# A change to a kernel

A Trainium2 kernel in raw Bass. Each change is traced through the code before it is run; then its result is given, and at the end why.

## The inputs

From the reference program:

~~~python
kernel_name = 'mk_conv_attn_hybrid_d2_conv_nhwc128_r2_5cfb89'
~~~

The reference program's inputs, by name, type and shape:

~~~text
x: float32 [2, 32, 32, 64]
L0_conv_norm1_g: float32 [64]
L0_conv_norm1_b: float32 [64]
L0_conv_qkv_w: float32 [64, 192]
L0_conv_qkv_b: float32 [192]
L0_conv_rpb: float32 [4, 13, 13]
L0_conv_proj_w: float32 [64, 64]
L0_conv_proj_b: float32 [64]
L0_conv_norm2_g: float32 [64]
L0_conv_norm2_b: float32 [64]
L0_conv_fc1_w: float32 [64, 256]
L0_conv_fc1_b: float32 [256]
L0_conv_fc2_w: float32 [256, 64]
L0_conv_fc2_b: float32 [64]
L1_attn_Wq: float32 [64, 512]
L1_attn_Wk: float32 [64, 512]
L1_attn_Wv: float32 [64, 512]
L1_attn_Wu: float32 [512, 64]
L1_attn_bu: float32 [64]
L1_ffn_ffn_w1: float32 [33, 19, 64, 256]
L1_ffn_ffn_b1: float32 [33, 19, 256]
L1_ffn_ffn_w2: float32 [33, 19, 256, 64]
L1_ffn_ffn_b2: float32 [33, 19, 64]
L1_ffn_wq: float32 [33, 19, 64, 64]
L1_ffn_wk: float32 [33, 19, 64, 64]
L1_ffn_wv: float32 [33, 19, 64, 64]
L1_ffn_wo: float32 [33, 19, 64, 64]
L1_ffn_attn_mask: bool [33, 19]
L1_ffn_ffn_mask: bool [33, 19]
~~~

## The kernel

This version passes the check below. Parts that the changes do not touch are left out, as marked.

~~~python
from contextlib import ExitStack
import numpy as np
import concourse.bass as bass
from concourse import mybir
F32 = mybir.dt.float32
F16 = mybir.dt.float16
I32 = mybir.dt.int32
U8 = mybir.dt.uint8
ALU = mybir.AluOpType
ACT = mybir.ActivationFunctionType
AX = mybir.AxisListType
P = 128
B, HH, WW, C = 2, 32, 32, 64
TOK = HH * WW
NT = TOK // P
BLK = 512
NB = TOK // BLK
EPS = 1e-5
NEG = -1e30
NH0, WIN = 4, 7
# ... lines 21 to 24 left out
NTILE = B * NT
UN0 = NTILE * NH0
NH1 = 8
NPAIR = NH1 // 2
QT = BLK // P
NG = B * NPAIR * NB
UNITS = NG * NT
# ... lines 32 to 35 left out
LN = 6
# ... lines 37 to 44 left out
def key_chunks(t):
    first, rows, kind = window_keys(t)
    at, n = first * WW, rows * WW
    out = []
    while n > 0:
# ... lines 50 to 52 left out
        at, n = at + k, n - k
    return out
VTILES = [(WW + P * j, min(P, TOK - WW - P * j)) for j in range(NT)] + [(0, P), (P, 3 * WW)]
LAG_SUM, LAG_DRAIN, LAG_PROJ, LAG_WEIGH = 6, 7, 8, 9
# ... lines 57 to 60 left out
AHEAD, LAG_VAL = 11, 2
Y_PHASE, PIECE_PHASE, SHIFT_PHASE = 2, 4, 6
def build(nc, a, out):
    ctx = ExitStack()
    with ctx:
        def sb(name, shape, dt=F32):
            return ctx.enter_context(nc.sbuf_tensor(name, shape, dt))
        def sem(name):
            return ctx.enter_context(nc.semaphore(name))
        PS = ctx.enter_context(nc.psum_tensor("PS", [P, 8, 512], F32))
# ... lines 71 to 88 left out
        fb1 = sb("fb1", [P, 2])
# ... lines 90 to 95 left out
        mix = sb("mix", [P, NPAIR, 2, C])
        wqk = sb("wqk", [P, 2, NH1, 2, C], F16)
        xall = sb("xall", [P, B * NT, C])
# ... lines 99 to 113 left out
        most = sb("most", [P, 2, QT, 2, 2])
# ... lines 115 to 161 left out
        G0 = [part_of_PT(2, TOK), prob[:, 0:2, :]]
        xT = part_of_PT(B, TOK)[0:C + 1]
        V0 = part_of_PT(B, NT + 2, NH0, 32)
        wT = part_of_PT(3, NPAIR, 2, C)
# ... lines 166 to 176 left out
        consts_made = sem("consts_made")
# ... lines 178 to 187 left out
        def core(name):
            return {k: sem(f"{name}_{k}") for k in
                    ("scored", "biased", "maxed", "exped", "inverted", "scaled", "lo_turned", "hi_turned",
                     "lo_drained", "hi_drained", "out_summed", "out_drained", "y_filled", "y_drained")}
        c0 = core("nat")
        side_filled = sem("side_filled")
        side_drained = {"act": sem("side_drained_by_scalar"), "dve": sem("side_drained_by_vector")}
# ... lines 195 to 198 left out
        biased = sem("nat_residual_biased")
        summed = sem("nat_heads_summed")
        attended = sem("nat_residual_made")
        c1 = {k: sem(f"glob_{k}") for k in
              ("tried", "tried_max", "scored", "exped", "out_summed", "out_drained", "y_filled", "y_drained")}
        most_joined = sem("glob_most_joined")
# ... lines 205 to 210 stand in the diff
        piece_filled = sem("glob_piece_filled")
        piece_high = sem("glob_piece_high_made")
        piece_drained = sem("glob_piece_drained")
        weighed = sem("glob_weighed")
# ... lines 215 to 242 left out
        def plan(img, what, banks, who):
            for n, bank in enumerate(banks):
                SIDE.append(((what, img, n), bank, who[n]))
        for img in range(B):
            plan(img, "x", ((0, 1), (2, 3))[img], ("act", "dve"))
            plan(img, "q", (2, 3), ("dve", "dve"))
            plan(img, "k", ((0, 1), (2, 3))[img], ("dve", "dve"))
            plan(img, "v", (2, 3), ("dve", "dve"))
        plan(0, "wT", (2, 3, 2), ("dve",) * 3)
# ... lines 252 to 259 stand in the diff
        split = [key for key, _, _ in SIDE if key[0] in "qka"]
        def side_bank(key):
            return PS[:, SIDE[order[key]][1], :]
        def side_wait(e, key):
            n = order[key]
            who = SIDE[n][2]
# ... lines 266 to 277 stand in the diff
            nf = e.alloc_register("fed")
            nu = e.alloc_register("updates")
            for r in (na, nf, nu):
                e.reg_mov(r, 0)
# ... lines 282 to 322 left out
                r = start - i + WIN - 1
                part = slice(WW * di, WW * (di + 1))
                emit(di, copy(tabs[kind][part, :, start - first:start - first + WIN, :], toff[:, :, r:r + WIN, :], *args))
        def group(g):
# ... lines 327 to 333 stand in the diff
            return PS[:, 6 + (g + 1) % 2, :]
# ... lines 335 to 342 stand in the diff
            bu, bg = base(n), base(ngroups)
            def score(u):
                g, lane, qt = u // GRP, u % 2, (u % GRP) // 2
# ... lines 346 to 348 left out
                for part in range(2):
                    for j in range(NB):
                        mm = pe.matmul(scores2[u % 2][:, j * BLK:(j + 1) * BLK], qS[:, part, lane, q0:q0 + P],
                                       kS[:, lane, j * BLK:(j + 1) * BLK], start=(part == 0), stop=(part == 1))
                mm.then_inc(s["scored"], 1)
            def turn(u):
                pe.wait_ge(s["scaled"], bu + (u + 1))
                for half, bank, filled, drained in ((0, LO, "lo_turned", "lo_drained"),
# ... lines 357 to 363 left out
                    tr.then_inc(s[filled], 1)
# ... lines 365 to 393 left out
        def _(pe):
            def fill(key, mms):
                n = order[key]
                before = [m for m in range(n) if SIDE[m][1] == SIDE[n][1]]
                if before:
                    side_wait(pe, SIDE[before[-1]][0])
                mms(side_bank(key)).then_inc(side_filled, 1)
            def turn_norm(what, img, k, twice=False, blocks=range(NB)):
                pe.wait_ge(normed, k)
                for blk in blocks:
                    def tr(bank):
                        for j in range(QT):
                            t = blk * QT + j
                            n, src = (P, V[:, img * NT + t, :]) if twice else (C, xn[:, (k - 1) % 2, t, :])
                            m = pe.transpose(bank[0:n, j * P:(j + 1) * P], src, ident[:, :])
                        return m
                    fill((what, img, blk), tr)
            def queries_keys(what, img):
                w = wqk0[:, "qk".index(what)].rearrange("c h l d -> c (h l d)")
                for blk in range(NB):
                    if what == "q":
                        side_wait(pe, ("x", img, blk))
                    fill((what, img, blk), lambda bank: pe.matmul(
                        bank, w, xT[:, img, blk * BLK:(blk + 1) * BLK],
                        start=True, stop=True))
            def value_tiles(img):
                for n, tiles in enumerate((range(NT), range(NT, NT + 2))):
                    def go(bank):
                        for m, j in enumerate(tiles):
                            t0, k = VTILES[j]
                            mm = pe.matmul(bank[0:k, m * C:(m + 1) * C], xT[:, img, t0:t0 + k], wqkv[:, 2, :],
# ... lines 425 to 434 stand in the diff
                def go(bank):
                    for t in tiles:
                        for half in range(2):
                            mm = pe.matmul(bank[:, t * C:(t + 1) * C], G0[img][:, half, t * P:(t + 1) * P],
                                           fc2[:, half, :], start=(half == 0), stop=(half == 1))
# ... lines 440 to 445 stand in the diff
                    go(side_bank(("mlp", img, 0)))
            def turn_weights(n):
                def go(bank):
                    for pair in range(NPAIR):
                        m = pe.transpose(bank[:, pair * P:(pair + 1) * P],
                                         w1[:, n, 2 * pair:2 * pair + 2, :].rearrange("p h c -> p (h c)"), ident[:, :])
                    return m
                fill(("wT", 0, n), go)
            def mix_weights(lane):
                rows = slice(C * lane, C * lane + C)
                for n in range(2):
                    side_wait(pe, ("wT", 0, n))
                def go(bank):
                    for pair in range(NPAIR):
                        m = pe.matmul(bank[:, pair * C:(pair + 1) * C],
                                      wT[rows, 0, pair].rearrange("p a c -> p (a c)"), wT[rows, 1, pair, 0, :],
                                      start=True, stop=True)
                    return m
                fill(("mix", 0, lane), go)
            def fold_values():
                side_wait(pe, ("wT", 0, 2))
                def go(bank):
                    for pair in range(NPAIR):
                        for lane in range(2):
                            rows = slice(C * lane, C * lane + C)
                            m = pe.matmul(bank[rows, pair * C:(pair + 1) * C], wT[rows, 2, pair, 0, :],
                                          wu0[rows, pair, :], start=True, stop=True)
                    return m
                fill(("wu", 0, 0), go)
# ... lines 475 to 496 left out
            def nat_score(u):
                T, h = u // NH0, u % NH0
                img, t = T // NT, T % NT
                first, rows, kind = window_keys(t)
                if u >= 2:
                    pe.wait_ge(c0["biased"], u - 1)
                if u == UN0 // B:
                    side_wait(pe, ("k", 1, 0))
                    side_wait(pe, ("k", 1, 1))
                keep_busy(PS[:, u % 2, :])
                hr = slice(32 * h, 32 * h + 32)
                for part in range(2):
                    mm = pe.matmul(PS[:, u % 2, 0:rows * WW], q0S[hr, img, part, t * P:(t + 1) * P],
                                   k0S[hr, img, first * WW:(first + rows) * WW],
                                   start=(part == 0), stop=(part == 1))
                mm.then_inc(c0["scored"], 1)
            def nat_turn(u):
                pe.wait_ge(c0["exped"], u + 1)
                half = ("lo", "hi")[u % 2]
                bank = (LO, HI)[u % 2]
                if u >= 2:
                    pe.wait_ge(c0[half + "_drained"], u // 2)
                keep_busy(bank)
                for n, (_, k, _) in enumerate(key_chunks(u // NH0 % NT)):
                    tr = pe.transpose(bank[:, n * P:(n + 1) * P], prob[:, u % 3, n * P:(n + 1) * P], ident[:, :])
                tr.then_inc(c0[half + "_turned"], 1)
            def nat_values(T):
                for half in ("lo", "hi"):
                    pe.wait_ge(c0[half + "_drained"], NH0 // 2 * (T + 1))
                if T == NT:
                    side_wait(pe, ("v", 1, 1))
                if T >= 1:
                    pe.wait_ge(c0["out_drained"], T)
                chunks = key_chunks(T % NT)
                for n, (_, k, slot) in enumerate(chunks):
                    for h in range(NH0):
                        mm = pe.matmul(OB[32 * h:32 * h + 32, 0:P], V0[0:k, T // NT, slot, h, :],
                                       PT0[0:k, (T * NH0 + h) % (2 * NH0), n, :],
                                       start=(n == 0), stop=(n == len(chunks) - 1))
                mm.then_inc(c0["out_summed"], 1)
            def nat_project(T):
                if T:
                    pe.wait_ge(c0["y_drained"], T)
                pe.wait_ge(c0["out_drained"], T + 1)
                pe.matmul(YB[:, 0:NH0 * C + NH0], OT0[:, T % 2, :], pw0[:, :], start=True, stop=True)\
                  .then_inc(c0["y_filled"], 1)
            def project(n, bank):
                g, lane = PIECES[n]
                _, pair, blk, _ = group(g)
                for part in range(2):
# ... lines 547 to 600 stand in the diff
                qt, half = u // 2, u % 2
                if a:
                    pe.wait_ge(c1["tried_max"], a)
                if u == 0:
                    pe.wait_ge(piece_drained, 2 * (g + 1))
                q0 = toks.start + qt * P
                k0 = img * TOK + half * BLK
                for lane, keys in enumerate((aS, aH)):
                    rows = slice(C * lane, C * lane + C)
                    mm = pe.matmul(PS[:, 2 + lane, :], qS[rows, 0, lane, q0:q0 + P], keys[rows, k0:k0 + BLK],
                                   start=True, stop=True)
                mm.then_inc(c1["tried"], 1)
            def scores(t):
                g, kt = divmod(t, NT)
                img, _, _, toks = group(g)
                if kt == 0:
# ... lines 617 to 624 stand in the diff
                        mm = pe.matmul(PS[:, score_banks(t) + lane, :], aS[:, k0:k0 + P], qS[:, part, lane, toks],
                                       start=(part == 0), stop=(part == 1))
                mm.then_inc(c1["scored"], 1)
            def glob_values(v):
                g, kt = divmod(v, NT)
                img = group(g)[0]
# ... lines 631 to 640 stand in the diff
                    if g == (ROW_T + 3) // NT:
                        pe.wait_ge(control_ready, 1)
                    if g >= 2:
                        pe.wait_ge(c1["y_drained"], 2 * (g - 1))
                for lane in range(2):
                    cols = slice(C * lane, C * lane + C)
                    mm = pe.matmul(PS[cols, 6 + g % 2, :], V[:, img * NT + kt, cols], PT[:, g % 2, lane, kt, :],
                                   start=(kt == 0), stop=(kt == NT - 1))
                if kt == NT - 1:
                    mm.then_inc(c1["out_summed"], 1)
            def head_outputs(g, half):
                pair = group(g)[1]
                if half == 0:
                    pe.wait_ge(c1["out_drained"], g + 1)
                else:
                    pe.wait_ge(c1["y_drained"], 2 * g + 1)
# ... lines 657 to 661 left out
                mm.then_inc(c1["y_filled"], 1)
            def turn_shift(g):
                pe.wait_ge(shift_made, g + 1)
                pe.wait_ge(piece_drained, min(2 * (g + 3), 2 * NG))
                if g >= 2:
                    pe.wait_ge(c1["y_drained"], 2 * (g - 1))
# ... lines 668 to 673 left out
            def turn_state(blk, bank):
                which = ("lo", "hi")[blk % 2]
                for j in range(QT):
                    m = pe.transpose(bank[0:C, j * P:(j + 1) * P], xn[:, blk // NB, (blk % NB) * QT + j, :], ident[:, :])
# ... lines 678 to 683 stand in the diff
                    scores(t)
                if 0 <= t + AHEAD < UNITS:
                    try_scores(t + AHEAD)
                if 0 <= t - LAG_VAL < UNITS:
                    glob_values(t - LAG_VAL)
# ... lines 689 to 720 stand in the diff
                if t == STATE_T:
                    pe.wait_ge(normed, 3 * B + 1)
                    pe.wait_ge(shift_drained, 2 * (STATE_T // NT + 2))
                    turn_state(0, small_bank(STATE_T // NT))
# ... lines 725 to 727 left out
                if t == ROW_T:
                    pe.wait_ge(shift_drained, 2 * (ROW_T // NT + 2))
# ... lines 730 to 814 left out
        def act_attention(act, s, base, ngroups):
            n = GRP * ngroups
            bu, bg = base(n), base(ngroups)
            for i in range(n + LAG_YD):
                if i < n:
# ... lines 820 to 822 left out
                    act.activation(prob[:, i % 3, :], scores2[i % 2], ACT.Exp, bias=negm[:, i % 4:i % 4 + 1],
                                   scale=1.0, accum_out=rsum[:, i % 4:i % 4 + 1]).then_inc(s["exped"], 1)
# ... lines 825 to 835 left out
        def _(act):
# ... lines 837 to 851 left out
            def drain(key, out, func, **kw):
                act.wait_ge(side_filled, order[key] + 1)
                n = out.shape[0]
                ins = act.activation(out, side_bank(key)[0:n, :], func, **kw)
                ins.then_inc(*((side_high, 1) if key in split else (side_drained["act"], 1)))
            def drain_x(img, what, col):
                dst = xT[0:C, img, :] if what == "x" else yT[img]
                drain((what, img, 0), dst[:, 0:BLK], ACT.Identity, scale=norm[:, col:col + 1],
                      bias=norm[:, col + 1:col + 2])
# ... lines 861 to 866 left out
            def drain_h(img, blk):
                for half in range(2):
                    drain(("h", img, 2 * blk + half), G0[img][:, half, blk * BLK:(blk + 1) * BLK], ACT.Gelu,
                          bias=fb1[:, half:half + 1], scale=1.0)
            def drain_a(img, blocks=range(NB)):
                for blk in blocks:
                    key = ("a", img, blk)
# ... lines 874 to 891 left out
            def high_part(piece, bank, scales=(None, 1.0 / C), made=piece_high):
                what, lane, blk = piece
                if what == "v":
                    half = QT // 2
                    ins = act.activation(V[:, blk * QT:blk * QT + half, :],
                                         bank[:, 0:half * P].rearrange("p (t c) -> p t c", t=half), ACT.Copy)
                else:
                    dst = kS[:, lane] if what == "k" else qS[:, 0, lane]
                    ins = act.activation(dst[:, blk * BLK:(blk + 1) * BLK], bank, ACT.Copy,
                                         scale=scales["kq".index(what)])
                ins.then_inc(made, 1)
            def high_query(n, bank):
                g, lane = PIECES[n]
                act.wait_ge(piece_filled, n + 1)
                act.activation(qS[:, 0, lane, group(g)[3]], bank, ACT.Copy, scale=1.0 / C).then_inc(piece_high, 1)
# ... lines 907 to 912 left out
            for i in range(UN0 + LAG_DRAIN - NH0 + 1):
                if i < UN0:
# ... lines 915 to 919 left out
                    act.activation(prob[:, i % 3, 0:w], sbias[:, i % 3, 0:w], ACT.Exp,
                                   bias=negm[:, i % 4:i % 4 + 1], scale=-1.0).then_inc(c0["exped"], 1)
                u = i - 2
                if 0 <= u < UN0 and u % 2 == 0:
                    act.wait_ge(c0["lo_turned"], u // 2 + 1)
                    nat_drain(act.activation, ACT.Copy, LO, u).then_inc(c0["lo_drained"], 1)
                if i >= LAG_DRAIN and (i - LAG_DRAIN) % NH0 == 0:
                    T = (i - LAG_DRAIN) // NH0
                    act.wait_ge(c0["out_summed"], T + 1)
                    act.activation(OT0[:, T % 2, :], OB[:, 0:P], ACT.Copy).then_inc(c0["out_drained"], 1)
                if i == at_step["x", 1][1]:
                    drain_x(1, "x", 0)
# ... lines 932 to 939 left out
                if i == at_step["wu", 0][1]:
                    drain_values()
                if i == at_step["y", 0][1]:
                    drain_x(0, "y", 2)
                if i == at_step["h", 0][1]:
                    drain_h(0, 0)
                if i == at_step["H", 0][1]:
# ... lines 947 to 955 stand in the diff
            for t in STEPS:
                g, phase = divmod(t, NT)
                if 0 <= t < UNITS:
                    act.wait_ge(c1["scored"], t + 1)
                    b0 = score_banks(t)
                    act.activation(PT[:, g % 2, :, phase, :], PS[:, b0:b0 + 2, :], ACT.Exp).then_inc(c1["exped"], 1)
                if 1 <= g <= NG and phase == 1:
                    act.wait_ge(c1["out_summed"], g)
# ... lines 964 to 984 stand in the diff
                    drain_a(1, (1,))
                if t == STATE_T:
                    drain_state(0, small_bank(STATE_T // NT))
# ... lines 988 to 995 left out
            def attend(na, step, slot):
# ... lines 997 to 999 left out
                twice = ws[:, :, :].rearrange("c n (o d) -> c n o d", o=1).to_broadcast([C, 3, 2, C])
                for rows in (slice(0, C), slice(C, P)):
                    act.activation(wsS[rows, 0], twice, ACT.Copy).then_inc(routed_high, 1)
# ... lines 1003 to 1006 left out
                act.wait_ge(c2["y_drained"], base(N2["y"]) + N2["y"])
            def feed(nf, step, slot):
# ... lines 1009 to 1019 left out
                for two, bank in enumerate((LO, HI)):
                    act.wait_ge(ffn_out_filled, act.snap(nf * 2) + (two + 1))
                    act.activation(aT[:, 2 * two * BLK:(2 * two + 1) * BLK], bank[0:C, :], ACT.Identity,
                                   bias=b2s[0:C, 0:1], scale=1.0).then_inc(rf["lo_drained"], 1)
            scan(act, attend, feed, None)
        @block.gpsimd
        def _(pool):
# ... lines 1027 to 1079 left out
            def split_weights():
                side_wait(pool, ("mix", 0, 1))
                twice = mix[:, :, :, :].rearrange("p n l (o c) -> p (n l) o c", o=1).to_broadcast([P, NH1, 2, C])
# ... lines 1083 to 1131 left out
        def _(dve):
# ... lines 1133 to 1136 left out
            def moment(k, x, n):
# ... lines 1138 to 1153 left out
            def moments(k, x):
                for n in range(LN):
                    moment(k, x, n)
# ... lines 1157 to 1167 left out
            def filled(key):
                dve.wait_ge(side_filled, order[key] + 1)
                return side_bank(key)
            def tiles_of(img):
                return slice(img * NT, (img + 1) * NT)
            def drain_x(img, what, col):
                bank = filled((what, img, 1))
                dst = xT[0:C, img, :] if what == "x" else yT[img]
                dve.tensor_scalar(dst[:, BLK:TOK], bank[0:C, :], norm[:, col:col + 1], norm[:, col + 1:col + 2],
                                  ALU.mult, ALU.add).then_inc(side_drained["dve"], 1)
# ... lines 1178 to 1199 left out
            def low_part(piece, bank, scales=(None, 1.0 / C), done=piece_drained):
                what, lane, blk = piece
                toks = slice(blk * BLK, (blk + 1) * BLK)
                if what == "v":
                    half = QT // 2
# ... lines 1205 to 1213 left out
            def weigh_heads(T):
# ... lines 1215 to 1219 left out
                dve.tensor_tensor(yh[:, T % YH], YB[:, 0:NH0 * C].rearrange("p (h c) -> p h c", h=NH0),
                                  rinv0[:, T % 2, :].rearrange("p (h o) -> p h o", o=1).to_broadcast([P, NH0, C]),
                                  ALU.mult).then_inc(c0["y_drained"], 1)
            def add_mlp(img):
# ... lines 1224 to 1226 left out
                dve.tensor_tensor(x1, xb[:, tiles_of(img), :], bank.rearrange("p (t c) -> p t c", t=NT), ALU.add)\
                   .then_inc(side_drained["dve"], 1)
                side_wait(dve, ("mlp", img, 0))
                dve.tensor_tensor(x2[:, tiles_of(img), :], x1, rows(bu1[:, :]), ALU.add).then_inc(biased, 1)
            def drain_a(img, blocks=range(NB)):
                for blk in blocks:
                    toks = slice(img * TOK + blk * BLK, img * TOK + (blk + 1) * BLK)
                    dve.tensor_tensor(aS[C:P, toks], split_bank(("a", img, blk))[C:P, :], aH[C:P, toks], ALU.subtract)\
                       .then_inc(side_drained["dve"], 1)
            def centre_weights(n):
                bank = filled(("wT", 0, n)).rearrange("p (m c) -> p m c", c=C)
                dve.tensor_copy(wT0[:, n, :], bank[:, :, 0]).then_inc(weights_first, 1)
                dve.wait_ge(weights_first, n + 1)
                dve.tensor_tensor(wT[:, n].rearrange("p n a c -> p (n a) c"), bank, bc(wT0[:, n, :], 2 * NPAIR), ALU.subtract)\
                   .then_inc(side_drained["dve"], 1)
            def low_query(n, bank):
                g, lane = PIECES[n]
                toks = group(g)[3]
# ... lines 1245 to 1250 stand in the diff
            dve.wait_ge(bias_expanded, 1)
            dve.wait_ge(consts_made, 2)
            n = NH0 * REL
            for bank in range(4):
                j0, k = 9 * bank, min(9, WW - 9 * bank)
                last = dve.tensor_tensor(tall[:, :, j0:j0 + k].rearrange("p n j -> p j n"),
                                         PS[0:WW, 4 + bank, 0:k * n].rearrange("p (j n) -> p j n", n=n),
# ... lines 1258 to 1261 left out
            drain_x(0, "x", 0)
# ... lines 1263 to 1266 left out
            dve.tensor_reduce(low_rows[:, :], second, AX.XY, ALU.add, negate=True).then_inc(low_rows_made, 1)
# ... lines 1268 to 1270 left out
            dve.wait_ge(consts_made, 3)
# ... lines 1272 to 1276 left out
            for i in range(UN0 + LAG_WEIGH - NH0 + 1):
                if i == (NT - 1) * NH0:
                    dve.wait_ge(last_table_made, ROWS)
                if i < UN0:
                    _, nrows, kind = window_keys(i // NH0 % NT)
# ... lines 1282 to 1285 left out
                    dve.tensor_tensor_reduce(sbias[:, i % 3, 0:w], PS[:, i % 2, 0:w],
                                             tabs[kind][:, i % NH0, :, :].rearrange("p a b -> p (a b)"),
                                             1.0, -3 * NEG, ALU.add, ALU.min, negm[:, i % 4:i % 4 + 1])\
                       .then_inc(c0["biased"], 1)
                u = i - 2
                if 0 <= u < UN0 and u % 2 == 1:
                    dve.wait_ge(c0["hi_turned"], u // 2 + 1)
                    nat_drain(dve.tensor_copy, None, HI, u).then_inc(c0["hi_drained"], 1)
# ... lines 1294 to 1299 left out
                if i == at_step["x", 1][1]:
                    drain_x(1, "x", 0)
                if i == at_step["q", 1][1]:
                    drain_q(1)
                if i == at_step["k", 1][1]:
                    drain_k(1)
                if i == at_step["v", 1][1]:
                    drain_v(1)
                if i == at_step["wT", 0][1]:
                    centre_weights(0)
                    centre_weights(1)
                if i == at_step["wk", 0][1]:
# ... lines 1312 to 1319 stand in the diff
                    drain_x(0, "y", 2)
                if i == at_step["mlp", 0][1]:
                    add_mlp(0)
                if 0 < i - at_step["mlp", 0][1] <= LN // 2:
                    for n in range(2):
                        moment(4, xall[:, tiles_of(0), :], 2 * (i - at_step["mlp", 0][1] - 1) + n)
                if i == LN3_STEP:
# ... lines 1327 to 1340 stand in the diff
                                  most[:, g % 2, :, 1, :], ALU.min).then_inc(most_joined, 1)
                dve.wait_ge(most_joined, g + 1)
                dve.tensor_scalar(shift16[:, g % 2], most2[:, g % 2], 1.0 / KEYC, None, ALU.mult).then_inc(shift_made, 1)
            def weigh_outputs(g, half):
                dve.wait_ge(c1["y_filled"], 2 * g + half + 1)
                qts = slice(2 * half, 2 * half + 2)
# ... lines 1347 to 1349 left out
                dve.wait_ge(weighed, 4 * g + half + 1)
                dve.tensor_tensor(yw[:, qts], y[:, :, :, 0:C],
                                  w.rearrange("p t (l o) -> p t l o", o=1).to_broadcast([P, 2, 2, C]), ALU.mult)\
                   .then_inc(c1["y_drained"], 1)
            def add_outputs(g):
                img, _, blk, _ = group(g)
                part = x2[:, blk * QT:(blk + 1) * QT, :]
                dve.wait_ge(biased, 2 + img)
                dve.wait_ge(c1["y_drained"], 2 * g + 2)
                dve.tensor_tensor(part, part, yw[:, :, 0, :], ALU.add).then_inc(weighed, 1)
                dve.wait_ge(weighed, 4 * g + 3)
                dve.tensor_tensor(part, part, yw[:, :, 1, :], ALU.add).then_inc(weighed, 1)
# ... lines 1362 to 1416 left out
            def drain_state(img, bank):
                dve.wait_ge(r3["hi_filled"], img + 1)
                dve.tensor_copy(aT[:, img * TOK + BLK:(img + 1) * TOK], bank[0:C, :]).then_inc(r3["hi_drained"], 1)
            for t in STEPS:
                g, phase = divmod(t, NT)
# ... lines 1422 to 1432 stand in the diff
                    drain_a(1, (0,))
                if t == INPUT_T + 2:
                    drain_a(1, (1,))
# ... lines 1436 to 1440 left out
                if 0 <= t + AHEAD < UNITS:
                    greatest(t + AHEAD)
                if phase == PIECE_PHASE and 0 <= g + 1 < NG:
                    join_greatest(g + 1)
                if 1 <= g <= NG and phase == PIECE_PHASE + 1:
# ... lines 1446 to 1459 stand in the diff
                    key_table(t - KEY_T)
                if t == STATE_MOMENT_T:
                    dve.wait_ge(weighed, 4 * NG // B)
                if 0 <= t - STATE_MOMENT_T < LN:
                    moment(3 * B + 1, x2[:, tiles_of(0), :], t - STATE_MOMENT_T)
                if t == STATE_DIVIDE_T:
                    divide(3 * B + 1)
            dve.wait_ge(weighed, 4 * NG)
# ... lines 1468 to 1476 left out
            def attend(na, step, slot):
# ... lines 1478 to 1480 left out
                twice = ws[:, :, :].rearrange("c n (o d) -> c n o d", o=1).to_broadcast([C, 3, 2, C])
# ... lines 1482 to 1517 left out
        def _(sp):
# ... lines 1519 to 1590 left out
~~~

## The check

Each version is built for the chip and then run in the instruction-level simulator with its race detector on. The run must end, and the outputs must be finite and agree with the reference within bounds. A version can fail by a data race, a semaphore race, a deadlock, NaN or inf, wrong values, a read of memory that it has not written, or a refusal by the build. The simulator fills memory that was never written with NaN and refuses most reads of bytes that still belong to an earlier tile. The race detector takes semaphore waits and drains, with what follows from them, as order. Queue order serves between TensorE's matmuls and transposes, except in the row-tile case below; on another engine it does not order a compute instruction's write after an earlier compute instruction's read, whatever the distance. It also counts as data races, when nothing orders them, two engines on one PSUM bank and 32-partition quadrant, reads included; two matmuls from different row tiles of one tiling mode into one bank and quadrant; and two Pool instructions in which different Q7 cores both read or both write the same 16 partitions, the cores being counted from each operand's start partition. A wait on an engine's compute instruction covers its earlier compute instructions. Most reads of SBUF or PSUM bytes last written under another tensor's name are refused, padding included.

## Change 1, to the kernel above

~~~diff
--- before.py
+++ after.py
@@ -205,6 +205,7 @@
         shift_made = sem("glob_shift_made")
         shift_filled = sem("glob_shift_filled")
         shift_drained = sem("glob_shift_drained")
+        gelu_made = sem("glob_gelu_made")
         weights_loaded = sem("glob_weights_loaded")
         weights_split = sem("glob_weights_split")
         weights_first = sem("glob_weights_first")
@@ -252,8 +253,8 @@
         plan(0, "mix", (3, 2), ("act",) * 2)
         plan(0, "wu", (3,), ("act",))
         for img in range(B):
-            plan(img, "y", ((2, 3), (6, 7))[img], ("act", "dve"))
-            plan(img, "h", ((2, 3, 2, 3), (0, 1, 4, 5))[img], ("act",) * 4)
+            plan(img, "y", ((2, 3), (7, 7))[img], ("act", "dve"))
+            plan(img, "h", ((2, 3, 2, 3), (7, 6, 6, 6))[img], ("act", ("act", "dve")[img], "act", "act"))
             plan(img, "mlp", ((3,), (7,))[img], ("dve",))
             plan(img, "a", ((2, 3), (7, 7))[img], ("dve", "dve"))
         order = {key: n for n, (key, _, _) in enumerate(SIDE)}
@@ -266,12 +267,13 @@
             e.wait_ge(side_drained[who], sum(w == who for _, _, w in SIDE[:n + 1]))
         at_step = {("x", 1): (9, 10), ("q", 1): (12, 13), ("k", 1): (15, 16), ("v", 1): (19, 20),
                    ("wT", 0): (24, 25), ("wk", 0): (27, 28), ("mix", 0): (30, 31), ("wu", 0): (33, 34),
-                   ("y", 0): (47, 48), ("h", 0): (49, 50), ("H", 0): (51, 52), ("mlp", 0): (53, 57),
-                   ("a", 0): (63, 64)}
-        PIECE_STEPS = (65, 66)
+                   ("y", 0): (45, 46), ("h", 0): (47, 48), ("H", 0): (49, 50), ("mlp", 0): (51, 53),
+                   ("a", 0): (59, 60)}
+        PIECE_STEPS = ((61, 62), (66, 67), (68, 69))
+        TRY_STEP, STEP0 = 63, -4
         LN1_STEP = 1
         SUM_STEP = 39
-        LN2_STEP, LN3_STEP = SUM_STEP + LN + 1, at_step["mlp", 0][1] + LN // 2 + 2
+        LN2_STEP, LN3_STEP = SUM_STEP + LN // 2 + 2, at_step["mlp", 0][1] + LN // 2 + 2
         def scan(e, attend, feed, after, ahead=None):
             word = e.alloc_register("word")
             na = e.alloc_register("attended")
@@ -327,7 +329,7 @@
             img, pair, b = g // (NPAIR * NB), g // NB % NPAIR, g % NB
             return img, pair, img * NB + b, slice(g % 4 * BLK, (g % 4 + 1) * BLK)
         PIECES = [(g, lane) for g in range(NG) for lane in range(2)]
-        STEPS = range(-AHEAD, UNITS + 6)
+        STEPS = range(STEP0, UNITS + 6)
         def score_banks(t):
             return (0, 4)[t % 2]
         def small_bank(g):
@@ -335,8 +337,8 @@
         ROUTED = [(what, lane, b) for what in ("k", "q") for lane in range(2) for b in range(NB)]
         ROUTED += [("v", None, b) for b in range(NB)]
         N_SPLIT, N_FSPLIT = 4 + len(ROUTED), 2 + B * NB
-        MOMENT_T, DIVIDE_T, TURN_T, HIDDEN_T = -10, -8, -7, -6
-        MLP_T, MOMENT2_T, DIVIDE2_T, INPUT_T, KEY_T = 7, 9, 14, 23, 27
+        MOMENT_T, DIVIDE_T, TURN_T, HIDDEN_T, GELU_T = -2, 5, 7, (9, 15, 16, 17), 18
+        MLP_T, MOMENT2_T, DIVIDE2_T, INPUT_T, KEY_T = 23, 26, 33, 39, 45
         STATE_MOMENT_T, STATE_DIVIDE_T, STATE_T, ROW_T = 70, 77, 79, 87
         def pe_attention(pe, s, base, ngroups, y_of):
             n = GRP * ngroups
@@ -425,10 +427,11 @@
                                            start=True, stop=True)
                         return mm
                     fill(("v", img, n), go)
-            def hidden(img, blk):
-                side_wait(pe, ("y", img, blk))
-                for half in range(2):
-                    fill(("h", img, 2 * blk + half), lambda bank: pe.matmul(
+            def hidden(img, parts):
+                for n in parts:
+                    blk, half = n // 2, n % 2
+                    side_wait(pe, ("y", img, blk))
+                    fill(("h", img, n), lambda bank: pe.matmul(
                         bank, fc1[:, half * P:(half + 1) * P], yT[img][:, blk * BLK:(blk + 1) * BLK],
                         start=True, stop=True))
             def mlp(img, tiles):
@@ -440,6 +443,8 @@
                     return mm
                 if tiles[0] == 0:
                     side_wait(pe, ("h", img, 3))
+                    if img:
+                        pe.wait_ge(gelu_made, 1)
                 if tiles[-1] == NT - 1:
                     go(side_bank(("mlp", img, 0))).then_inc(side_filled, 1)
                 else:
@@ -547,54 +552,6 @@
                     m = pe.matmul(bank, wqk[:, part, pair * 2 + lane, :, :].rearrange("p a c -> p (a c)"),
                                   aS[:, blk * BLK:(blk + 1) * BLK], start=(part == 0), stop=(part == 1))
                 m.then_inc(piece_filled, 1)
-            pe.wait_ge(consts_made, 3)
-            nat_score(0)
-            nat_score(1)
-            for i in range(UN0 + LAG_PROJ - NH0 + 1):
-                if i + 2 < UN0:
-                    nat_score(i + 2)
-                if 1 <= i <= UN0:
-                    nat_turn(i - 1)
-                if i >= LAG_SUM and (i - LAG_SUM) % NH0 == 0 and (i - LAG_SUM) // NH0 < NTILE:
-                    nat_values((i - LAG_SUM) // NH0)
-                if i >= LAG_PROJ and (i - LAG_PROJ) % NH0 == 0:
-                    nat_project((i - LAG_PROJ) // NH0)
-                if i == at_step["x", 1][0]:
-                    turn_norm("x", 1, 2)
-                if i == at_step["q", 1][0]:
-                    queries_keys("q", 1)
-                if i == at_step["k", 1][0]:
-                    queries_keys("k", 1)
-                if i == at_step["v", 1][0]:
-                    value_tiles(1)
-                if i == at_step["wT", 0][0]:
-                    pe.wait_ge(weights_loaded, 16 * 8)
-                    turn_weights(0)
-                    turn_weights(1)
-                if i == at_step["wk", 0][0]:
-                    turn_weights(2)
-                    mix_weights(0)
-                if i == at_step["mix", 0][0]:
-                    mix_weights(1)
-                if i == at_step["wu", 0][0]:
-                    fold_values()
-                if i == at_step["y", 0][0]:
-                    turn_norm("y", 0, 3)
-                if i == at_step["h", 0][0]:
-                    hidden(0, 0)
-                if i == at_step["H", 0][0]:
-                    hidden(0, 1)
-                if 0 <= i - at_step["mlp", 0][0] < NT // 2:
-                    mlp(0, range(2 * (i - at_step["mlp", 0][0]), 2 * (i - at_step["mlp", 0][0]) + 2))
-                if i == at_step["a", 0][0]:
-                    turn_norm("a", 0, 4, twice=True)
-                if i == PIECE_STEPS[0]:
-                    pe.wait_ge(weights_split, 1)
-                    pe.wait_ge(c0["biased"], UN0)
-                    side_wait(pe, ("a", 0, 0))
-                    side_wait(pe, ("a", 0, 1))
-                    for n in range(2):
-                        project(n, PS[:, n, :])
             def try_scores(a):
                 g, u = divmod(a, NT)
                 img, _, _, toks = group(g)
@@ -617,8 +574,6 @@
                     pe.wait_ge(shift_drained, 2 * (g + 1))
                 if t >= 2:
                     pe.wait_ge(c1["exped"], t - 1)
-                if t == 0:
-                    side_wait(pe, ("h", 1, 3))
                 k0 = img * TOK + kt * P
                 for part in range(2):
                     for lane in range(2):
@@ -631,10 +586,9 @@
                 pe.wait_ge(c1["exped"], v + 1)
                 if kt == 0:
                     pe.wait_ge(piece_drained, min(2 * (g + 3), 2 * NG))
-                    if g == 1:
-                        side_wait(pe, ("mlp", 1, 0))
-                    if g == 3:
-                        side_wait(pe, ("a", 1, 1))
+                    for key, at in ((("h", 1, 0), 1), (("h", 1, 3), 2), (("mlp", 1, 0), 3), (("a", 1, 1), 5)):
+                        if g == at:
+                            side_wait(pe, key)
                     if g == (STATE_T + 3) // NT:
                         pe.wait_ge(r3["lo_drained"], 1)
                         pe.wait_ge(r3["hi_drained"], 1)
@@ -678,6 +632,60 @@
                 m.then_inc(r3[which + "_filled"], 1)
             def show_row(bank=YB):
                 pe.transpose(bank[0:1, 0:C], aT[:, 0:1], ident[0:C, 0:C]).then_inc(row_turned, 1)
+            pe.wait_ge(consts_made, 3)
+            nat_score(0)
+            nat_score(1)
+            for i in range(UN0 + LAG_PROJ - NH0 + 1):
+                if i + 2 < UN0:
+                    nat_score(i + 2)
+                if 1 <= i <= UN0:
+                    nat_turn(i - 1)
+                if i >= LAG_SUM and (i - LAG_SUM) % NH0 == 0 and (i - LAG_SUM) // NH0 < NTILE:
+                    nat_values((i - LAG_SUM) // NH0)
+                if i >= LAG_PROJ and (i - LAG_PROJ) % NH0 == 0:
+                    nat_project((i - LAG_PROJ) // NH0)
+                if i == at_step["x", 1][0]:
+                    turn_norm("x", 1, 2)
+                if i == at_step["q", 1][0]:
+                    queries_keys("q", 1)
+                if i == at_step["k", 1][0]:
+                    queries_keys("k", 1)
+                if i == at_step["v", 1][0]:
+                    value_tiles(1)
+                if i == at_step["wT", 0][0]:
+                    pe.wait_ge(weights_loaded, 16 * 8)
+                    turn_weights(0)
+                    turn_weights(1)
+                if i == at_step["wk", 0][0]:
+                    turn_weights(2)
+                    mix_weights(0)
+                if i == at_step["mix", 0][0]:
+                    mix_weights(1)
+                if i == at_step["wu", 0][0]:
+                    fold_values()
+                if i == at_step["y", 0][0]:
+                    turn_norm("y", 0, 3)
+                if i == at_step["h", 0][0]:
+                    hidden(0, (0, 1))
+                if i == at_step["H", 0][0]:
+                    hidden(0, (2, 3))
+                if 0 <= i - at_step["mlp", 0][0] < 2:
+                    mlp(0, range(4 * (i - at_step["mlp", 0][0]), 4 * (i - at_step["mlp", 0][0]) + 4))
+                if i == at_step["a", 0][0]:
+                    turn_norm("a", 0, 4, twice=True)
+                for x, (at, _) in enumerate(PIECE_STEPS):
+                    if i == at:
+                        if x == 0:
+                            pe.wait_ge(weights_split, 1)
+                            side_wait(pe, ("a", 0, 0))
+                            side_wait(pe, ("a", 0, 1))
+                        else:
+                            pe.wait_ge(c0["biased"], UN0)
+                            pe.wait_ge(piece_drained, 2 * x)
+                        for lane in range(2):
+                            project(2 * x + lane, PS[:, (2, 0, 0)[x] + lane, :])
+                if TRY_STEP <= i:
+                    try_scores(i - TRY_STEP)
             for t in STEPS:
                 g, phase = divmod(t, NT)
                 if 0 <= t < UNITS:
@@ -689,32 +697,27 @@
                 if 1 <= g <= NG and phase in (Y_PHASE, Y_PHASE + 1):
                     head_outputs(g - 1, phase - Y_PHASE)
                 n = 2 * (g + 3) + phase - PIECE_PHASE
-                if phase in (PIECE_PHASE, PIECE_PHASE + 1) and 4 <= n < 2 * NG:
+                if phase in (PIECE_PHASE, PIECE_PHASE + 1) and 6 <= n < 2 * NG:
                     pe.wait_ge(piece_drained, n)
                     if g >= 1:
                         pe.wait_ge(c1["y_drained"], 2 * g)
-                    if g == -1:
-                        side_wait(pe, ("y", 1, 1))
                     project(n, small_bank(g))
                 if phase == SHIFT_PHASE and 0 <= g + 1 < NG:
+                    if g < 0:
+                        pe.wait_ge(c0["out_drained"], NTILE)
+                        pe.wait_ge(c0["y_drained"], NTILE)
                     turn_shift(g + 1)
-                if t == -AHEAD + 2:
-                    for n in (2, 3):
-                        pe.wait_ge(piece_drained, n)
-                        project(n, PS[:, n - 2, :])
+                if t in (TURN_T, HIDDEN_T[1], MLP_T, INPUT_T):
+                    pe.wait_ge(shift_drained, 2 * (t // NT + 2))
                 if t == TURN_T:
-                    pe.wait_ge(c0["out_drained"], NTILE)
-                    pe.wait_ge(c0["y_drained"], NTILE)
-                    turn_norm("y", 1, 5)
-                if t == HIDDEN_T:
-                    pe.wait_ge(piece_drained, 4)
-                    hidden(1, 0)
-                    hidden(1, 1)
+                    turn_norm("y", 1, 5, blocks=(0,))
+                if t == TURN_T + 1:
+                    turn_norm("y", 1, 5, blocks=(1,))
+                if t in HIDDEN_T:
+                    hidden(1, (HIDDEN_T.index(t),))
                 if t == MLP_T:
-                    pe.wait_ge(shift_drained, 2 * (MLP_T // NT + 2))
                     mlp(1, range(NT))
                 if t == INPUT_T:
-                    pe.wait_ge(shift_drained, 2 * (INPUT_T // NT + 2))
                     turn_norm("a", 1, 6, twice=True, blocks=(0,))
                 if t == INPUT_T + 1:
                     turn_norm("a", 1, 6, twice=True, blocks=(1,))
@@ -947,9 +950,10 @@
                     drain_h(0, 1)
                 if i == at_step["a", 0][1]:
                     drain_a(0)
-                if i == PIECE_STEPS[1]:
-                    for n in range(2):
-                        high_query(n, PS[:, n, :])
+                for x, (_, at) in enumerate(PIECE_STEPS):
+                    if i == at:
+                        for lane in range(2):
+                            high_query(2 * x + lane, PS[:, (2, 0, 0)[x] + lane, :])
             def drain_state(img, bank):
                 act.wait_ge(r3["lo_filled"], img + 1)
                 act.activation(aT[:, img * TOK:img * TOK + BLK], bank[0:C, :], ACT.Copy).then_inc(r3["lo_drained"], 1)
@@ -964,21 +968,23 @@
                     act.activation(OT[:, (g - 1) % 2, :], PS[:, 6 + (g - 1) % 2, :], ACT.Copy)\
                        .then_inc(c1["out_drained"], 1)
                 n = 2 * (g + 3) + phase - PIECE_PHASE
-                if phase in (PIECE_PHASE, PIECE_PHASE + 1) and 4 <= n < 2 * NG:
+                if phase in (PIECE_PHASE, PIECE_PHASE + 1) and 6 <= n < 2 * NG:
                     high_query(n, small_bank(g))
                 if phase == SHIFT_PHASE and 0 <= g + 1 < NG:
                     act.wait_ge(shift_filled, g + 2)
                     for lane in range(2):
                         act.activation(qS[0:1, 0, lane, group(g + 1)[3]], small_bank(g)[C * lane:C * lane + 1, :],
                                        ACT.Copy).then_inc(shift_drained, 1)
-                if t == -AHEAD + 2:
-                    for n in (2, 3):
-                        high_query(n, PS[:, n - 2, :])
                 if t == TURN_T:
                     drain_x(1, "y", 2)
-                if t == HIDDEN_T:
-                    drain_h(1, 0)
-                    drain_h(1, 1)
+                if t in HIDDEN_T and t != HIDDEN_T[1]:
+                    n = HIDDEN_T.index(t)
+                    drain(("h", 1, n), G0[1][:, n % 2, n // 2 * BLK:(n // 2 + 1) * BLK], ACT.Identity,
+                          bias=fb1[:, n % 2:n % 2 + 1], scale=1.0)
+                if t == GELU_T:
+                    side_wait(act, ("h", 1, 1))
+                    side_wait(act, ("h", 1, 3))
+                    act.activation(G0[1], G0[1], ACT.Gelu).then_inc(gelu_made, 1)
                 if t == INPUT_T:
                     drain_a(1, (0,))
                 if t == INPUT_T + 1:
@@ -1245,6 +1251,11 @@
                 dve.wait_ge(piece_high, n + 1)
                 dve.scalar_tensor_tensor(qS[:, 1, lane, toks], bank, 1.0 / C, qS[:, 0, lane, toks],
                                          ALU.mult, ALU.subtract).then_inc(piece_drained, 1)
+            def greatest(a):
+                g, u = divmod(a, NT)
+                dve.wait_ge(c1["tried"], a + 1)
+                dve.tensor_reduce(most[:, g % 2, u // 2, u % 2, :], PS[:, 2:4, :], AX.X, ALU.max, negate=True)\
+                   .then_inc(c1["tried_max"], 1)
             dve.wait_ge(x_loaded[0], 16)
             moments(1, xall[:, tiles_of(0), :])
             divide(1)
@@ -1312,8 +1323,9 @@
                     centre_weights(2)
                 if i == SUM_STEP:
                     dve.wait_ge(attended, NT)
-                if 0 < i - SUM_STEP <= LN:
-                    moment(3, xall[:, tiles_of(0), :], i - SUM_STEP - 1)
+                if 0 < i - SUM_STEP <= LN // 2:
+                    for n in range(2):
+                        moment(3, xall[:, tiles_of(0), :], 2 * (i - SUM_STEP - 1) + n)
                 if i == LN2_STEP:
                     divide(3)
                 if i == at_step["y", 0][1]:
@@ -1327,14 +1339,12 @@
                     divide(4, twice=True)
                 if i == at_step["a", 0][1]:
                     drain_a(0)
-                if i == PIECE_STEPS[1]:
-                    for n in range(2):
-                        low_query(n, PS[:, n, :])
-            def greatest(a):
-                g, u = divmod(a, NT)
-                dve.wait_ge(c1["tried"], a + 1)
-                dve.tensor_reduce(most[:, g % 2, u // 2, u % 2, :], PS[:, 2:4, :], AX.X, ALU.max, negate=True)\
-                   .then_inc(c1["tried_max"], 1)
+                for x, (_, at) in enumerate(PIECE_STEPS):
+                    if i == at:
+                        for lane in range(2):
+                            low_query(2 * x + lane, PS[:, (2, 0, 0)[x] + lane, :])
+                if TRY_STEP <= i:
+                    greatest(i - TRY_STEP)
             def join_greatest(g):
                 dve.wait_ge(c1["tried_max"], NT * (g + 1))
                 dve.tensor_tensor(most2[:, g % 2].rearrange("p l q -> p q l"), most[:, g % 2, :, 0, :],
@@ -1422,11 +1432,13 @@
                 if 1 <= g <= NG and phase in (Y_PHASE + 1, Y_PHASE + 2):
                     weigh_outputs(g - 1, phase - Y_PHASE - 1)
                 n = 2 * (g + 3) + phase - PIECE_PHASE - 1
-                if phase in (PIECE_PHASE + 1, PIECE_PHASE + 2) and 4 <= n < 2 * NG:
+                if phase in (PIECE_PHASE + 1, PIECE_PHASE + 2) and 6 <= n < 2 * NG:
                     low_query(n, small_bank(g))
-                if t == -AHEAD + 3:
-                    for n in (2, 3):
-                        low_query(n, PS[:, n - 2, :])
+                if t == TURN_T + 2:
+                    drain_x(1, "y", 2)
+                if t == HIDDEN_T[1] + 1:
+                    dve.tensor_scalar(G0[1][:, 1, 0:BLK], filled(("h", 1, 1)), fb1[:, 1:2], None, ALU.add)\
+                       .then_inc(side_drained["dve"], 1)
                 if t == MLP_T + 1:
                     add_mlp(1)
                 if t == INPUT_T + 1:
@@ -1446,14 +1458,12 @@
                     add_outputs(g - 1)
                 if t == MOMENT_T:
                     dve.wait_ge(attended, NTILE)
-                    moments(5, xall[:, tiles_of(1), :])
+                if 0 <= t - MOMENT_T < LN:
+                    moment(5, xall[:, tiles_of(1), :], t - MOMENT_T)
                 if t == DIVIDE_T:
                     divide(5)
-                if t == TURN_T:
-                    drain_x(1, "y", 2)
-                if 0 <= t - MOMENT2_T < LN // 2:
-                    for n in range(2):
-                        moment(6, xall[:, tiles_of(1), :], 2 * (t - MOMENT2_T) + n)
+                if 0 <= t - MOMENT2_T < LN:
+                    moment(6, xall[:, tiles_of(1), :], t - MOMENT2_T)
                 if t == DIVIDE2_T:
                     divide(6, twice=True)
                 if 0 <= t - KEY_T < 7:
~~~

### Trace

1. The hunks in order.
 - New semaphore `gelu_made`.
 - Banks and drainers for image 1's "y", "h": bank 7 twice, then 7, 6, 6, 6; part 1 of "h" moves to `dve`.
 - `at_step` shifts earlier; `PIECE_STEPS` becomes `((61, 62), (66, 67), (68, 69))`; `TRY_STEP, STEP0 = 63, -4`; `LN2_STEP` becomes 44.
 - `STEPS` starts at -4 instead of -11; the image 1 times change.
 - `hidden` takes parts; `mlp(1)` waits for `gelu_made`.
 - The PE first loop moves below the helpers, takes three pairs of pieces and `try_scores(i - TRY_STEP)`.
 - `scores(0)` loses its wait on ("h",1,3); `glob_values` waits on side keys at g = 1, 2, 3, 5.
 - PE `STEPS`: pieces only from n = 6, image 1 side work spread out.
 - ACT: three piece drains in the first loop, pre-Gelu `Identity` drains and one in-place Gelu.
 - DVE: `greatest` moves up, is called in the first loop; moments two per step or one per step; new drain of h part 1.

2. Image 1's banks. Values of group g use bank `6 + g % 2`, and `small_bank(g)` the other one. "y" runs at t=7 and 8 and h0 at t=9, all in bank 7. The shift at t=6 used bank 7, and PE waits `shift_drained` ≥ 2·(0+2) = 4 first. Group 1's values start in bank 7 at t=10, behind `side_wait` on ("h",1,0). h1 to h3 at t=15..17 use bank 6 after `shift_drained` ≥ 6; group 2's values (t=18) wait for ("h",1,3). mlp at t=23 is in bank 7 after `shift_drained` ≥ 8, and group 3 waits for it. "a" at t=39, 40 precedes group 5's values at t=42, which wait on ("a",1,1). Bank reuse closes.

3. SIDE order. PE fills y0, y1, h0, h1, h2, h3, mlp, a0, a1, which is the plan order, so `order[key] + 1` matches. DVE drains y1 (t=9), h1 (16), mlp (24), a (40, 41); ACT drains y0 (7), h0 (9), h2 (16), h3 (17). Each engine's order agrees with the plan's counts.

4. Who writes `G0[1]` before the Gelu? It is `prob[:, 0:2, :]`. ACT fills h0, h2, h3, DVE fills h1, and `side_wait(act, ("h", 1, 1))` with `("h", 1, 3)` waits for both engines' counts. Earlier PE reads of `prob` precede the `side_filled` increments that both writers wait on, and the task's rule lets a wait on an engine's compute instruction cover its earlier compute instructions. `mlp(1)` waits `gelu_made` ≥ 1. The Trainium skill's ScalarE page gives func(scale·in + bias), so adding `fb1` first and applying Gelu after is the same value. The operand `fb1[:, 1:2]` is a legal per-partition scalar for DVE.

5. The shortened LN steps. Moments of k=3 run two per step at 40, 41, 42 (6 in all = LN), divide at 44, transposed at 45. For k=4, 54..56, divide at 58, PE "a" at 59. Both keep all six moments.

6. The trip counts of the first loops, with NH0 = 4, NT = 8, NTILE = 16, UN0 = 64 and lags 6, 7, 8, 9.
 - PE: `range(UN0 + LAG_PROJ - NH0 + 1)` = range(69), i = 0..68.
 - ACT: `range(UN0 + LAG_DRAIN - NH0 + 1)` = range(68), i = 0..67. This fits its last drain, T=15 at 7+60 = 67.
 - DVE: `range(UN0 + LAG_WEIGH - NH0 + 1)` = range(70), i = 0..69.

 The old values (65, 66) lay inside all three.

7. Do all three engines meet the third pair, (68, 69)? PE projects pieces 4 and 5 at i=68, after `piece_drained` ≥ 4. DVE reaches i=69 and calls `low_query(4, ...)`, which has `dve.wait_ge(piece_high, n + 1)`, so `piece_high` ≥ 5. ACT should run `high_query(4, ...)` at i=69, but its loop ends at 67: only x=0 at 62 and x=1 at 67 run. `piece_high` stands at 4.

8. Could ACT supply pieces 4 and 5 later? In `STEPS`, n = 2·(g+3) + phase − 4 gives n=4 at t=-4 and 5 at t=-3, but the condition is now `6 <= n < 2 * NG`. The first later call is n=6 at t=4. Before it, at t=-2 (g=-1, phase 6), ACT executes `act.wait_ge(shift_filled, g + 2)`, that is ≥ 1. That needs `turn_shift(0)` on PE, which waits `shift_made` ≥ 1 and `piece_drained` ≥ min(2·(−1+1+3), …) = 6. `shift_made` comes from DVE's `join_greatest(0)` in `STEPS`, and `piece_drained` stands at 4. DVE is held at i=69, before `STEPS`. The default `made=piece_high` of `high_part` serves routed pieces, whose printed users come no earlier than the scan. No printed line lets ACT past.

9. The try sequence has the same kind of gap. PE calls `try_scores(i - 63)` for i = 63..68, so a = 0..5. In `STEPS`, `try_scores(t + AHEAD)` starts at -4+11 = 7. The call a=6 is issued nowhere on PE, while DVE calls `greatest(6)` at i=69. PE's `try_scores(7)` waits `tried_max` ≥ 7; DVE has made 6, and `greatest(6)` waits `tried` ≥ 7, with 6 made. These two wait on each other, independently of step 8.

10. Is anything met earlier? Pieces 0 and 1 in banks 2, 3 at i=61 follow ("a",0,*) drains; PE waits `piece_drained` ≥ 2 for tries at a=0 (u=0, g=0: 2·1), so banks 2, 3 are free by i=63. Pieces 2, 3 in banks 0, 1 wait on `biased` ≥ 64. Pieces 4, 5 reuse banks 0, 1 behind `piece_drained` ≥ 4. Tries within a=1..5 wait `tried_max`. No race shows before the stall.

11. Forecast: the loop bounds were left at 69 and 68 trips for PE and ACT while the new steps need i=69. On every schedule DVE halts at `piece_high` ≥ 5, ACT at `shift_filled` ≥ 1 and PE at `tried_max` ≥ 7. The run cannot end.

Verdict before the run: it deadlocks (chance of passing: 3 in 100).

### Result

The version deadlocked.

~~~text
DeadlockException: Deadlock detected!
simulate(): machine quiescent with 37 timeline(s) still parked — deadlock:
  core 0 I-1178: parked on SemWait { wait: SyncWait { sync_type: semaphore, id: 144, ant_name: Some("glob_tried_max"), wait_mode: sem_ge_imm, wait_value: Some(7), wait_reg: None }, receive_overhead_ns: 29 }
  core 0 I-4152: parked on SemWait { wait: SyncWait { sync_type: semaphore, id: 153, ant_name: Some("glob_shift_filled"), wait_mode: sem_ge_imm, wait_value: Some(1), wait_reg: None }, receive_overhead_ns: 8 }
[cut]
~~~

## Trying a fix

Step 9 explains glob_tried_max at 7: six tries were made, and try 6 belongs to i=69. Steps 7 and 8 explain glob_shift_filled at 1. Both missing bodies need i=69, so the PE and ACT loops must take DVE's bound, using LAG_WEIGH.

~~~diff
--- before.py
+++ after.py
@@ -636,5 +636,5 @@
             nat_score(0)
             nat_score(1)
-            for i in range(UN0 + LAG_PROJ - NH0 + 1):
+            for i in range(UN0 + LAG_WEIGH - NH0 + 1):
                 if i + 2 < UN0:
                     nat_score(i + 2)
@@ -914,5 +914,5 @@
             drain_k(0)
             bias_table(lambda di, ins: ins.then_inc(last_table_made, 1), act.activation, 2, ACT.Copy)
-            for i in range(UN0 + LAG_DRAIN - NH0 + 1):
+            for i in range(UN0 + LAG_WEIGH - NH0 + 1):
                 if i < UN0:
                     w = window_keys(i // NH0 % NT)[1] * WW
~~~

All three loops reach i=69. PE issues try 6 there and STEPS continues at 7; ACT raises piece_high to 6, so piece_drained can reach 6 for turn_shift(0). The guards give no extra natural-attention work at PE's i=69 or ACT's i=68 and 69: 61 and 62 are not multiples of 4. The remaining risk is image 1's later side work, never run so far, and memory shared in left-out lines, such as that of yT. Chance of passing: 76 in 100.

The patched version passed the check.

The run confirms that both loop bounds together clear the stall; neither was tested alone, and the patched version was not run on a chip. The patch cures the fault: it only issues the bodies that the change left out, with the waits they hold, and gives up no part of the change. "must take DVE's bound" is too strong: ACT's gap could also be mended in `PIECE_STEPS`, by moving the third drain to 67, inside ACT's old range; PE's missing try would remain.

## Why change 1 failed

The rule comes from the code: a wait needs an increment that some issued instruction makes. It decides the case twice, for the piece drains and, on its own, for the tries. Before the change the pair (65, 66) lay in all three first loops, and `STEPS` from -11 issued every try on both engines, so the tries were not split between two loops. The pieces already were: 0 and 1 in the first loops, the rest in `STEPS`, with none missing.

A chip would hang too (not run): the Trainium skill's page on hangs names unsatisfiable semaphore waits.

The trace in hindsight. The forecast was right. Steps 6 to 8 decided it, and step 9 found a second fault, independent of the pieces. The message confirms the PE and ACT waits; DVE's wait on `piece_high` ≥ 5 remains inferred. Either gap alone would leave these two printed waits, so the message does not tell the gaps apart; that there are two is read from the code. The patched version has neither fault, and its run ended with the rest of the change in place, which bears out the bank reuse of step 2. Step 8's remark on the default `made=piece_high` is not supported by the printed lines, which show no call of `high_part`.

To carry over. When work is moved to a step number inside loops that run separately on each engine, compute every engine's trip count and check that the step at which each engine acts lies in its own loop. When a sequence is split between two loops, check that each engine's last index in the first meets its first index in the second.
